# A change to a kernel

A Trainium2 kernel in raw Bass for eight cores. Each change is traced through the code before it is run; then its result is given, and at the end why.

## The inputs

From the reference program:

~~~python
kernel_name = 'mk_prb_d1_jaxref_1024_84a341'
def setup_inputs(seed: int = 0):
    np.random.seed(seed)
    _w = jnp.asarray
    def _L0_attn_setup():
        import jax, jax.numpy as jnp
        import numpy as np
        SCALE = 1024 ** (-0.5)
        key = jax.random.key(seed)
        ks = jax.random.split(key, 5)
        b, s, d = (4, 4096, 1024)
        x = jax.random.normal(ks[0], (b, s, d), dtype=jnp.float32)
        w_std = (2.0 / (d + d)) ** 0.5
        Wq = jax.random.normal(ks[1], (d, d), dtype=jnp.float32) * w_std
        Wk = jax.random.normal(ks[2], (d, d), dtype=jnp.float32) * w_std
        Wv = jax.random.normal(ks[3], (d, d), dtype=jnp.float32) * w_std
        Wr = jax.random.normal(ks[4], (d, d), dtype=jnp.float32) * w_std
        return {'x': x, 'Wq': Wq, 'Wk': Wk, 'Wv': Wv, 'Wr': Wr}
    _L0_attn_in = _L0_attn_setup()
    def _L0_ffn_setup():
        import jax, jax.numpy as jnp
        import numpy as np
        HIDDEN = 1024
        INNER = 4096
        def _weight_quant(w):
            scale = 1.0 / jnp.clip(jnp.mean(jnp.abs(w)), 1e-05)
            wq = jnp.clip(jnp.round(w * scale), -1.0, 1.0) / scale
            return w + jax.lax.stop_gradient(wq - w)
        def _act_quant(x):
            scale = 127.0 / jnp.clip(jnp.max(jnp.abs(x), axis=-1, keepdims=True), 1e-05)
            xq = jnp.clip(jnp.round(x * scale), -128.0, 127.0) / scale
            return x + jax.lax.stop_gradient(xq - x)
        def _bitlinear(x, w):
            return jnp.einsum('bsi,oi->bso', _act_quant(x), _weight_quant(w))
        key = jax.random.key(seed)
        k0, k1, k2, k3 = jax.random.split(key, 4)
        x = jax.random.normal(k0, (4, 2048, HIDDEN), dtype=jnp.float32)
        w_gate = jax.random.normal(k1, (INNER, HIDDEN), dtype=jnp.float32) / np.sqrt(HIDDEN)
        w_up = jax.random.normal(k2, (INNER, HIDDEN), dtype=jnp.float32) / np.sqrt(HIDDEN)
        w_down = jax.random.normal(k3, (HIDDEN, INNER), dtype=jnp.float32) / np.sqrt(INNER)
        return {'x': x, 'w_gate': w_gate, 'w_up': w_up, 'w_down': w_down}
    _L0_ffn_in = _L0_ffn_setup()
    _d = {
        "L0_attn_x": _L0_attn_in["x"],
        "L0_attn_Wq": _L0_attn_in["Wq"],
        "L0_attn_Wk": _L0_attn_in["Wk"],
        "L0_attn_Wv": _L0_attn_in["Wv"],
        "L0_attn_Wr": _L0_attn_in["Wr"],
        "L0_ffn_w_gate": _L0_ffn_in["w_gate"],
        "L0_ffn_w_up": _L0_ffn_in["w_up"],
        "L0_ffn_w_down": _L0_ffn_in["w_down"],
    }
    _x0 = _d["L0_attn_x"]
    _d["L0_attn_x"] = jax.random.normal(jax.random.fold_in(jax.random.key(seed), 1), (16, 2048, 1024), dtype=_x0.dtype)
    del _x0
    return _d
~~~

## The kernel

This version passes the check below. Parts that the changes do not touch are left out, as marked.

~~~python
import numpy as np
import concourse.bass as bass
import concourse.mybir as mybir
from concourse.bass_utils import run_bass_kernel_spmd
from contextlib import ExitStack
F32 = mybir.dt.float32
BF16 = mybir.dt.bfloat16
FP8 = mybir.dt.float8e4
AF = mybir.ActivationFunctionType
ALU = mybir.AluOpType
AX = mybir.AxisListType
B = 2
S = 2048
D = 1024
I = 4096
TP = 128
NTB = S // TP
NT = B * NTB
SCALE = float(D) ** -0.5
EPS = 1e-5
# ... lines 21 to 27 stand in the diff
bn mv ln rstd xn16 tn xnT xnT_st
q q_max q_exp q_rec q_w2 q_sum gq
k p_max p_exp p_rec p_w2 k_sum gk_row gk_mm gk_col
cv_wq cv_wk cv_wv cv_wr wabs ws_red ws_mm ws_mean ws_inv
t_round t_low tern
wp0 wp1 wc0 wc1 wc_st0 wc_st1 wc_ld
xq_ld0 xq_ld1 xc xm xinv xs cgu xr xi tx xiT
gu g h hm hx hinv hs hr hq hq_st
hq_ld0 hq_ld1 th hqT xt_ld0 xt_ld1 xr_ld0 xr_ld1 c z cd d y y_st0 y_st1""".split()
def build_nc():
    nc = bass.Bass("TRN2", target_bir_lowering=False, dynamic_dma_scratch_size=2048)
    x_h = nc.dram_tensor("x", [NT * TP, D], F32, kind="ExternalInput").ap()
    wq_h = nc.dram_tensor("wq", [D, D], F32, kind="ExternalInput").ap()
    wk_h = nc.dram_tensor("wk", [D, D], F32, kind="ExternalInput").ap()
    wvT_h = nc.dram_tensor("wvT", [D, D], F32, kind="ExternalInput").ap()
    wr_h = nc.dram_tensor("wr", [D, D], F32, kind="ExternalInput").ap()
    wgT_h = nc.dram_tensor("wgT", [D, I], F32, kind="ExternalInput").ap()
    wuT_h = nc.dram_tensor("wuT", [D, I], F32, kind="ExternalInput").ap()
    wdT_h = nc.dram_tensor("wdT", [I, D], F32, kind="ExternalInput").ap()
    y_h = nc.dram_tensor("y", [NT * TP, D], F32, kind="ExternalOutput").ap()
    xnT_h = nc.dram_tensor("xnT_s", [NT * TP, D], BF16, kind="Internal").ap()
    hq_h = nc.dram_tensor("hq_s", [NT * TP, I], BF16, kind="Internal").ap()
    wc1_h = nc.dram_tensor("wc1_s", [128, 8 * D], BF16, kind="Internal").ap()
    def sb(name, shape, dtype, off_kb):
        return nc.alloc_sbuf_tensor_at(name, shape, dtype, offset=int(off_kb * KB)).ap()
# ... lines 53 to 62 left out
    wmean = sb("wmean", [128, 4], F32, 4.21875)
    winv = sb("winv", [128, 4], F32, 4.25)
    gkcol = sb("gkcol", [128, 16], F32, 4.28125)
    bnst = cut(sb("bnst", [128, 24], F32, 4.34375), 2, 12)
    hm4 = sb("hm4", [128, 4], F32, 4.4375)
    mv = sb("mv", [128, 2 * NT], F32, 4.46875)
    cgu = sb("cgu", [128, 2 * NT], F32, 4.71875)
    def column(name, i):
        return sb(name, [128, NT], F32, 4.96875 + 0.125 * i)
    lnv, rstd, qneg, qsum, qrec = [column(n, i) for i, n in enumerate(
        ("lnv", "rstd", "qneg", "qsum", "qrec"))]
    pneg, psum_, prec, xmax, xinv, xsc = [column(n, 5 + i) for i, n in enumerate(
        ("pneg", "psum_", "prec", "xmax", "xinv", "xsc"))]
    hmax, hinv, hsc, cdv = [column(n, 11 + i) for i, n in enumerate(
        ("hmax", "hinv", "hsc", "cdv"))]
    wg8 = sb("wg8", [128, 8 * I], FP8, 8.25)
    wu8 = sb("wu8", [128, 8 * I], FP8, 40.25)
    wq_sb = sb("wq_sb", [128, 8 * D], BF16, 40.25)
# ... lines 81 to 87 stand in the diff
    h_sb = sb("h_sb", [128, I], F32, 120.25)
    wk_sb = [sb("wk0_sb", [128, 8 * D], BF16, 136.25), sb("wk1_sb", [128, 8 * D], BF16, 40.25)]
    wc_sb = sb("wc_sb", [128, 8 * D], BF16, 136.25)
    wring = cut(sb("wring", [128, NW * D], F32, 152.25), NW, D)
    xring = cut(sb("xring", [128, 4 * D], F32, 176.25), 4, D)
    tlow = cut(sb("tlow", [128, 2 * D], BF16, 192.25), 2, D)
    junk = sb("junk", [128, D], BF16, 196.25)
    gqbc = cut(sb("gqbc", [128, 2 * D], F32, 198.25), 2, D)
    e_sb = cut(sb("e_sb", [128, 2 * D], F32, 206.25), 2, D)
    w2 = cut(sb("w2", [128, 2 * D], BF16, 214.25), 2, D)
    xc = sb("xc", [128, D], F32, 198.25)
    g_sb = cut(sb("g_sb", [128, 2 * 512], F32, 202.25), 2, 512)
    xi = sb("xi", [128, D], BF16, 206.25)
# ... lines 101 to 103 left out
    hqT_b = sb("hqT_b", [128, I], BF16, 8.25)
    P01 = nc.alloc_psum_tensor("P01", [128, D], F32).ap()
    P23 = nc.alloc_psum_tensor("P23", [128, D], F32).ap()
    P45 = nc.alloc_psum_tensor("P45", [128, D], F32).ap()
# ... lines 108 to 110 left out
    pair = [P01, P23]
# ... lines 112 to 114 left out
    def half(ap, i):
        return ap[:, i * 512:(i + 1) * 512]
    def blk(ap, k):
        return ap[:, k * 128:(k + 1) * 128]
    def col(ap, t):
        return ap[:, t:t + 1]
    def on_slot(n, t):
        return 16 * (t // n + 1)
    def hqT_home(q):
        return hqT_b if q >= NT - LAG and (q - (NT - LAG)) % 2 == 0 else hqT_a
    def piece_order():
        out = [("wq", k) for k in range(8)]
        for t in range(NT):
            out.append(("absg", t))
            if 18 <= t < 26:
                out.append(("wk", t - 18))
        for t in range(NT):
            out.append(("absu", t))
            if 3 <= t < 11:
# ... lines 134 to 149 stand in the diff
    POS = {p: i for i, p in enumerate(PIECES)}
# ... lines 151 to 157 stand in the diff
            return wvT_h[k * 128:(k + 1) * 128, :]
        if kind == "wr":
            return wr_h[(k % 8) * 128:(k % 8 + 1) * 128, :]
# ... lines 161 to 171 stand in the diff
    def piece_at(p):
        i = POS[p]
        return wring[i % NW], "w_ld%d" % (i % NW), 16 * (i // NW + 1)
    with ExitStack() as stack:
        M = {n: stack.enter_context(nc.semaphore(n)) for n in EVENTS}
        block = stack.enter_context(nc.Block())
        def sync_prog(e):
            pos = [0]
            def pieces_through(p):
                while pos[0] <= POS[p]:
                    i = pos[0]
                    if i >= NW:
                        name, value = piece_freed(PIECES[i - NW])
                        e.wait_ge(M[name], value)
                    e.dma_start(out=wring[i % NW], in_=piece_src(PIECES[i])).then_inc(
                        M["w_ld%d" % (i % NW)], 16)
                    pos[0] += 1
# ... lines 189 to 195 left out
            def down_loads(q):
# ... lines 197 to 199 left out
                else:
                    e.wait_ge(M["k_sum"], NT)
                    e.wait_ge(M["wc_st%d" % s], 4 * 16)
                    e.wait_ge(M["xnT_st"], 16 * NT)
                e.dma_start(out=xt[s], in_=xnT_h[rows(q), :]).then_inc(M["xt_ld%d" % s], 16)
                if q >= 2:
                    e.wait_ge(M["y_st%d" % s], on_slot(2, q - 2))
                e.dma_start(out=xring[2 + s], in_=x_h[rows(q), :]).then_inc(M["xr_ld%d" % s], 16)
                e.wait_ge(M["hq_st"], 16 * (q + 1))
                for r in range(4):
                    if 4 * q + r >= 2:
                        e.wait_ge(M["th"], 4 * q + r - 1)
                    e.dma_start(out=hqr[r % 2], in_=hq_h[rows(q), r * D:(r + 1) * D]).then_inc(
                        M["hq_ld%d" % (r % 2)], 16)
# ... lines 214 to 230 stand in the diff
            e.wait_ge(M["y_st1"], 16 * NTB)
        def gpsimd_prog(e):
            e.iota(iotat[:], [[1, 128]], channel_multiplier=-1,
                   allow_small_or_imprecise_dtypes=True).then_inc(M["iota"], 1)
        def vector_prog(e):
            e.memset(ones_b[:], 1.0).then_inc(M["consts"], 1)
            e.memset(ones_f[:], 1.0).then_inc(M["consts"], 1)
            e.memset(epsv[:], EPS).then_inc(M["consts"], 1)
            e.memset(magv[:], MAGIC).then_inc(M["consts"], 1)
            e.wait_ge(M["iota"], 1)
            e.tensor_single_scalar(ident[:], iotat[:], 0.0, ALU.is_equal).then_inc(M["consts"], 1)
            def moments(t):
                xb = xring[t % 4]
                e.wait_ge(M["x_ld%d" % (t % 4)], on_slot(4, t))
                for i in range(2):
                    e.bn_stats(bnst[t % 2][:, 6 * i:6 * i + 6], half(xb, i)).then_inc(M["bn"], 1)
                e.wait_ge(M["bn"], 2 * t + 2)
                e.bn_aggr(mv[:, 2 * t:2 * t + 2], bnst[t % 2]).then_inc(M["mv"], 1)
            def normalise(t):
                e.wait_ge(M["rstd"], t + 1)
                if t >= 2:
                    e.wait_ge(M["tn"], t - 1)
                e.tensor_scalar(xn16[t % 2], xring[t % 4], col(mv, 2 * t), col(rstd, t),
                                ALU.subtract, ALU.mult).then_inc(M["xn16"], 1)
            def to_bf16(p, home, event, scale):
                slot, sem, value = piece_at(p)
                e.wait_ge(M[sem], value)
                e.tensor_scalar_mul(home, slot, scale).then_inc(M[event], 1)
            def query_max(t):
                e.wait_ge(M["q"], t + 1)
                e.reduce_max(col(qneg, t), pair[t % 2][:], axis=AX.X,
                             negate=True).then_inc(M["q_max"], 1)
            def query_weighted(t):
                e.wait_ge(M["q_exp"], t + 1)
                e.reciprocal(col(qrec, t), col(qsum, t)).then_inc(M["q_rec"], 1)
# ... lines 266 to 268 left out
                e.scalar_tensor_tensor(w2[t % 2], pair[t % 2][:], col(qrec, t), e_sb[t % 2],
                                       ALU.mult, ALU.mult).then_inc(M["q_w2"], 1)
            def key_weight(n):
                b, k = divmod(n, 8)
                slot, sem, value = piece_at(("wk", n))
                e.wait_ge(M[sem], value)
                e.wait_ge(M["gq"], b + 1)
                e.tensor_tensor(wk_sb[b][:, k * D:(k + 1) * D], slot, gqbc[b],
                                ALU.mult).then_inc(M["cv_wk"], 1)
            def key_max(t):
                e.wait_ge(M["k"], t + 1)
                e.reduce_max(col(pneg, t), pair[t % 2][:], axis=AX.X,
                             negate=True).then_inc(M["p_max"], 1)
            def key_weighted(t):
                e.wait_ge(M["p_exp"], t + 1)
                e.reciprocal(col(prec, t), col(psum_, t)).then_inc(M["p_rec"], 1)
                e.wait_ge(M["p_rec"], t + 1)
                if t >= 2:
                    e.wait_ge(M["k_sum"], t - 1)
                else:
                    e.wait_ge(M["q_sum"], NT)
                e.scalar_tensor_tensor(w2[t % 2], pair[t % 2][:], col(prec, t), e_sb[t % 2],
                                       ALU.mult, ALU.mult).then_inc(M["p_w2"], 1)
            def weight_sum(i):
                e.wait_ge(M["wabs"], 32 * (i + 1))
                e.reduce_sum(col(wred, i), wsum[:, 32 * i:32 * i + 32],
                             axis=AX.X).then_inc(M["ws_red"], 1)
            def weight_mean(i):
                e.wait_ge(M["ws_mm"], i + 1)
                e.tensor_scalar(col(wmean, i), P7f[:, 0:1], 1.0 / (I * D), 1e-5, ALU.mult,
                                ALU.max).then_inc(M["ws_mean"], 1)
                e.wait_ge(M["ws_mean"], i + 1)
                e.reciprocal(col(winv, i), col(wmean, i)).then_inc(M["ws_inv"], 1)
            def ternary(kind, k):
                n = {"rndg": 0, "rndu": 32, "rndd": 64}[kind] + k
                slot, _, _ = piece_at((kind, k))
                e.wait_ge(M["t_round"], n + 1)
                if n >= 2:
                    e.wait_ge(M["tern"], n - 1)
                e.tensor_scalar(tlow[n % 2], slot, MAGIC, 1.0, ALU.subtract,
                                ALU.min).then_inc(M["t_low"], 1)
                if kind == "rndd":
# ... lines 311 to 317 stand in the diff
                                    saturate=False).then_inc(M["tern"], 1)
            def key_total(b):
                e.wait_ge(M["gk_mm"], b + 1)
                e.tensor_scalar_mul(gkcol[:, 8 * b:8 * b + 8], P6f[:, 0:8],
# ... lines 322 to 342 stand in the diff
            weight_sum(0)
            for t in range(NT):
# ... lines 345 to 373 stand in the diff
                                ALU.subtract, ALU.mult).then_inc(M["xc"], 1)
                e.wait_ge(M["xc"], t + 1)
                e.reduce_max(col(xmax, t), xc[:], axis=AX.X,
                             apply_absolute_value=True).then_inc(M["xm"], 1)
                e.wait_ge(M["xm"], t + 1)
                e.tensor_scalar(col(xinv, t), col(xmax, t), 1e-5, 1.0 / 127.0, ALU.max,
# ... lines 380 to 387 stand in the diff
                e.wait_ge(M["xr"], t + 1)
# ... lines 389 to 412 stand in the diff
                e.scalar_tensor_tensor(h_sb[:, jj * 512:(jj + 1) * 512], half(P23, jj % 2),
                                       col(cgu, 2 * t + 1), g_sb[n % 2], ALU.mult,
                                       ALU.mult).then_inc(M["h"], 1)
                if jj % 2 == 1:
                    r = jj // 2
                    e.wait_ge(M["h"], n + 1)
                    e.reduce_max(hm4[:, r:r + 1], h_sb[:, r * D:(r + 1) * D], axis=AX.X,
                                 apply_absolute_value=True).then_inc(M["hm"], 1)
            def quantise_h(t):
                e.wait_ge(M["hm"], 4 * t + 4)
                e.reduce_max(col(hmax, t), hm4[:], axis=AX.X).then_inc(M["hx"], 1)
                e.wait_ge(M["hx"], t + 1)
                e.tensor_scalar(col(hinv, t), col(hmax, t), 1e-5, 1.0 / 127.0, ALU.max,
                                ALU.mult).then_inc(M["hinv"], 1)
                e.wait_ge(M["hinv"], t + 1)
                e.reciprocal(col(hsc, t), col(hinv, t)).then_inc(M["hs"], 1)
# ... lines 429 to 431 left out
                for r in range(4):
                    hr = h_sb[:, r * D:(r + 1) * D]
                    e.tensor_scalar(hr, hr, col(hsc, t), MAGIC, ALU.mult,
                                    ALU.add).then_inc(M["hr"], 1)
                    e.wait_ge(M["hr"], 4 * t + r + 1)
                    e.tensor_scalar_sub(hq[:, r * D:(r + 1) * D], hr, MAGIC).then_inc(M["hq"], 1)
            def add_rows(q, i):
                if i == 0:
                    e.wait_ge(M["xr_ld%d" % (q % 2)], on_slot(2, q))
                    e.tensor_scalar_mul(col(cdv, q), col(hinv, q), wmean[:, 2:3]).then_inc(M["cd"], 1)
                e.wait_ge(M["c"], 2 * q + i + 1)
                xr = half(xring[2 + q % 2], i)
                e.tensor_tensor(xr, xr, half(P45, i), ALU.add).then_inc(M["z"], 1)
            def add_down(q):
                e.wait_ge(M["cd"], q + 1)
                for i in range(2):
                    e.wait_ge(M["d"], 2 * q + i + 1)
                    e.wait_ge(M["z"], 2 * q + i + 1)
# ... lines 450 to 474 stand in the diff
            for q in range(NT - LAG, NT):
                add_rows(q, 0)
                add_rows(q, 1)
                add_down(q)
        def scalar_prog(e):
            e.preload_act_table_set("natural_log_exp_and_others")
            def x_load(t):
                if t >= 4:
                    e.wait_ge(M["xn16"], t - 3)
                e.dma_start(out=xring[t % 4], in_=x_h[rows(t), :]).then_inc(
                    M["x_ld%d" % (t % 4)], 16)
            def inv_std(t):
                e.wait_ge(M["mv"], t + 1)
                e.activation(col(lnv, t), col(mv, 2 * t + 1), AF.Ln,
                             bias=epsv[:, 0:1]).then_inc(M["ln"], 1)
                e.wait_ge(M["ln"], t + 1)
                e.activation(col(rstd, t), col(lnv, t), AF.Exp, scale=-0.5).then_inc(M["rstd"], 1)
            def rows_out(t):
                e.wait_ge(M["tn"], t + 1)
                e.copy(xnT[t], tbank[t % 2][:]).then_inc(M["xnT"], 1)
            def rows_store(t):
                e.wait_ge(M["xnT"], t + 1)
                e.dma_start(out=xnT_h[rows(t), :], in_=xnT[t]).then_inc(M["xnT_st"], 16)
            def query_exp(t):
# ... lines 499 to 501 left out
                e.activation(e_sb[t % 2], pair[t % 2][:], AF.Exp, bias=col(qneg, t),
                             accum_out=col(qsum, t)).then_inc(M["q_exp"], 1)
            def key_exp(t):
                e.wait_ge(M["p_max"], t + 1)
                if t >= 2:
                    e.wait_ge(M["p_w2"], t - 1)
                e.activation(e_sb[t % 2], pair[t % 2][:], AF.Exp, bias=col(pneg, t),
                             accum_out=col(psum_, t)).then_inc(M["p_exp"], 1)
            def query_total(b):
                e.wait_ge(M["q_sum"], NTB * (b + 1))
                e.copy(gqbc[b], P45[:]).then_inc(M["gq"], 1)
            def key_row(b):
                e.wait_ge(M["k_sum"], NTB * (b + 1))
                e.copy(gqbc[b][0:1, :], P45[0:1, :]).then_inc(M["gk_row"], 1)
            def sum_abs(n):
                slot, sem, value = piece_at((("absg", "absu", "absd")[n // 32], n % 32))
                e.wait_ge(M[sem], value)
                if n:
                    e.wait_ge(M["wabs"], n)
                e.activation(junk[:], slot, AF.Abs, accum_out=col(wsum, n)).then_inc(M["wabs"], 1)
            def round_piece(n):
                i = n // 32
                slot, sem, value = piece_at((("rndg", "rndu", "rndd")[i], n % 32))
                e.wait_ge(M["ws_inv"], i + 1)
# ... lines 526 to 549 stand in the diff
                    query_total(1)
                if t == 17:
                    key_row(0)
                key_exp(t)
                sum_abs(32 + t)
# ... lines 555 to 568 stand in the diff
                    e.wait_ge(M["gu"], 8 * (t - 1))
                e.copy(xiT[t % 2], P7[:]).then_inc(M["xiT"], 1)
            def silu(t, jj):
                n = 8 * t + jj
                e.wait_ge(M["gu"], n + 1)
                if n >= 2:
                    e.wait_ge(M["h"], n - 1)
                e.activation(g_sb[n % 2], half(P01, jj % 2), AF.Silu,
                             scale=col(cgu, 2 * t)).then_inc(M["g"], 1)
            def hqT_out(q, r):
                e.wait_ge(M["th"], 4 * q + r + 1)
                if q:
                    e.wait_ge(M["d"], 2 * q if q < NT - LAG else 2 * (q - 1))
                e.copy(hqT_home(q)[:, r * D:(r + 1) * D], P6[:]).then_inc(M["hqT"], 1)
            def hq_store(t):
                e.wait_ge(M["hq"], 4 * t + 4)
                e.dma_start(out=hq_h[rows(t), :], in_=hq[:]).then_inc(M["hq_st"], 16)
            def y_store(q):
                e.wait_ge(M["y"], 2 * q + 2)
                e.dma_start(out=y_h[rows(q), :], in_=xring[2 + q % 2]).then_inc(
                    M["y_st%d" % (q % 2)], 16)
# ... lines 590 to 600 stand in the diff
                        hq_store(t - 1)
                    if jj == 2 and q >= 1:
# ... lines 603 to 617 stand in the diff
                    hqT_out(q, r)
                y_store(q - 1)
            y_store(NT - 1)
        def tensor_prog(e):
            e.wait_ge(M["consts"], NCONST)
            def turned(bank, of, event):
                for k in range(8):
                    inst = e.transpose(blk(bank, k), blk(of, k), ident[:])
                inst.then_inc(M[event], 1)
            def turn_rows(t):
                e.wait_ge(M["xn16"], t + 1)
                if t >= 2:
                    e.wait_ge(M["xnT"], t - 1)
# ... lines 631 to 636 stand in the diff
                                        start=(k == 0), stop=(k == 7))
                inst.then_inc(M[event], 1)
            def query(t):
                e.wait_ge(M["xnT"], t + 1)
                if t >= 2:
                    e.wait_ge(M["q_w2"], t - 1)
                project(t, wq_sb, "q")
            def key(t):
                e.wait_ge(M["p_w2"] if t >= 2 else M["q_w2"], t - 1 if t >= 2 else NT - 1 + t)
                if t % NTB == 0:
                    e.wait_ge(M["cv_wk"], 8 * (t // NTB + 1))
                project(t, wk_sb[t // NTB], "k")
            def total(t, event):
                for i in range(2):
                    inst = e.matmul(half(P45, i), ones_b[:], half(w2[t % 2], i),
                                    start=(t % NTB == 0), stop=(t % NTB == NTB - 1))
                inst.then_inc(M[event], 1)
# ... lines 654 to 658 left out
            def key_sum(t):
                e.wait_ge(M["p_w2"], t + 1)
                if t == 0:
                    e.wait_ge(M["gq"], 2)
                if t == NTB:
                    e.wait_ge(M["gk_row"], 1)
                total(t, "k_sum")
            def weight_total(i):
                e.wait_ge(M["ws_red"], i + 1)
                e.matmul(P7f[:, 0:1], ones_f[:], col(wred, i), start=True,
                         stop=True).then_inc(M["ws_mm"], 1)
            def key_column(b):
                e.wait_ge(M["gk_row"], b + 1)
                for k in range(8):
                    inst = e.matmul(P6f[:, k:k + 1], blk(gqbc[b], k)[0:1, :], ones_f[0:1, 0:1],
# ... lines 674 to 684 stand in the diff
                key(t)
                if t == 0:
                    query_sum(NT - 1)
                else:
                    key_sum(t - 1)
                if t == 1:
                    weight_total(0)
                if t == 18:
                    key_column(0)
# ... lines 694 to 725 stand in the diff
                for k in range(8):
                    c = k * I + jj * 512
                    e.matmul(half(P01, jj % 2), blk(xiT[t % 2], k), wg8[:, c:c + 512],
                             start=(k == 0), stop=(k == 7))
                    inst = e.matmul(half(P23, jj % 2), blk(xiT[t % 2], k), wu8[:, c:c + 512],
                                    start=(k == 0), stop=(k == 7))
                inst.then_inc(M["gu"], 1)
            def turn_hidden(q, r):
                e.wait_ge(M["hq_ld%d" % (r % 2)], 16 * (2 * q + r // 2 + 1))
                if 4 * q + r:
                    e.wait_ge(M["hqT"], 4 * q + r)
                turned(P6, hqr[r % 2], "th")
            def rows_times_joint(q, i):
# ... lines 739 to 744 left out
                for k in range(8):
                    c = k * D + i * 512
                    inst = e.matmul(half(P45, i), blk(xt[q % 2], k), wc_sb[:, c:c + 512],
                                    start=(k == 0), stop=(k == 7))
                inst.then_inc(M["c"], 1)
            def down(q, turn_next):
                e.wait_ge(M["hqT"], 4 * q + 4)
                home = hqT_home(q)
                for i in range(2):
                    e.wait_ge(M["z"], 2 * q + i + 1)
                    for k in range(32):
                        c = k * D + i * 512
                        inst = e.matmul(half(P45, i), blk(home, k), wd8[:, c:c + 512],
                                        start=(k == 0), stop=(k == 31))
                        if k == 31:
                            inst.then_inc(M["d"], 1)
# ... lines 761 to 773 stand in the diff
                    if jj == 4 and t + 1 < NT:
                        turn_xi(t + 1)
                    if q >= 0 and jj in (5, 6):
                        rows_times_joint(q, jj - 5)
                if q == 0:
                    e.wait_ge(M["tern"], 96)
                if q >= 0:
                    down(q, t == NT - 1)
            for q in range(NT - LAG, NT):
                rows_times_joint(q, 0)
                rows_times_joint(q, 1)
                down(q, q + 1 < NT)
# ... lines 786 to 792 left out
def kernel(L0_attn_x, L0_attn_Wq, L0_attn_Wk, L0_attn_Wv, L0_attn_Wr,
           L0_ffn_w_gate, L0_ffn_w_up, L0_ffn_w_down):
    x = np.ascontiguousarray(np.asarray(L0_attn_x, dtype=np.float32))
    wq = np.ascontiguousarray(np.asarray(L0_attn_Wq, dtype=np.float32))
    wk = np.ascontiguousarray(np.asarray(L0_attn_Wk, dtype=np.float32))
    wvT = np.ascontiguousarray(np.asarray(L0_attn_Wv, dtype=np.float32).T)
    wr = np.ascontiguousarray(np.asarray(L0_attn_Wr, dtype=np.float32))
# ... lines 800 to 802 left out
    if not _NC_CACHE:
        _NC_CACHE.append(build_nc())
    nc = _NC_CACHE[0]
    in_maps = []
    for c in range(8):
        in_maps.append({
            "x": np.ascontiguousarray(x[2 * c:2 * c + 2].reshape(NT * TP, D)),
            "wq": wq, "wk": wk, "wvT": wvT, "wr": wr,
# ... lines 811 to 815 left out
~~~

## The check

Each version is built for the chip and then run in the instruction-level simulator with its race detector on. The run must end, and the outputs must be finite and agree with the reference within bounds. A version can fail by a data race, a semaphore race, a deadlock, NaN or inf, wrong values, a read of memory that it has not written, or a refusal by the build. The simulator fills memory that was never written with NaN and refuses most reads of bytes that still belong to an earlier tile.

## Change 1, to the kernel above

~~~diff
--- before.py
+++ after.py
@@ -21,7 +21,7 @@
 KB = 1024
 MAGIC = 1.5 * 2.0 ** 23
 NW = 6
-LAG = 5
+LAG = 9
 NCONST = 5
 EVENTS = """iota consts
 x_ld0 x_ld1 x_ld2 x_ld3 w_ld0 w_ld1 w_ld2 w_ld3 w_ld4 w_ld5
@@ -81,7 +81,7 @@
     xn16 = cut(sb("xn16", [128, 2 * D], BF16, 56.25), 2, D)
     xnT = cut(sb("xnT", [128, NT * D], BF16, 72.25), NT, D)
     wvT_sb = sb("wvT_sb", [128, 8 * D], BF16, 72.25)
-    wr_sb = [sb("wr0_sb", [128, 8 * D], BF16, 88.25), sb("wr1_sb", [128, 8 * D], BF16, 104.25)]
+    wr_sb = sb("wr_sb", [128, 8 * D], BF16, 88.25)
     wd8 = sb("wd8", [128, 32 * D], FP8, 72.25)
     hqT_a = sb("hqT_a", [128, I], BF16, 104.25)
     hq = sb("hq", [128, I], BF16, 112.25)
@@ -134,16 +134,15 @@
                 out.append(("wk", t + 5))
             if t >= 2:
                 out.append(("rndg", t - 2))
-            if 17 <= t < 25:
-                out.append(("wv", t - 17))
-            if 24 <= t:
-                out.append(("wr", t - 24))
-        out += [("rndg", 30), ("rndg", 31)] + [("rndu", k) for k in range(8)]
-        out += [("wr", 8 + k) for k in range(8)]
-        for m in range(8):
-            out.append(("wq2", m))
-            out += [("rndu", 8 + 3 * m + i) for i in range(3)]
-        out += [("absd", k) for k in range(32)]
+        out += [("rndg", 30), ("rndg", 31)] + [("rndu", k) for k in range(32)]
+        for jj in range(8):
+            out += [("wv", jj), ("wr", jj), ("absd", jj)]
+        for b in range(2):
+            for jj in range(8):
+                out += [("wq2", 8 * b + jj), ("absd", 8 + 16 * b + jj)]
+            if b == 0:
+                for jj in range(8):
+                    out += [("wr", 8 + jj), ("absd", 16 + jj)]
         out += [("rndd", k) for k in range(32)]
         return out
     PIECES = piece_order()
@@ -151,7 +150,7 @@
     def piece_src(p):
         kind, k = p
         if kind in ("wq", "wq2"):
-            return wq_h[k * 128:(k + 1) * 128, :]
+            return wq_h[(k % 8) * 128:(k % 8 + 1) * 128, :]
         if kind == "wk":
             return wk_h[(k % 8) * 128:(k % 8 + 1) * 128, :]
         if kind == "wv":
@@ -161,11 +160,11 @@
         if kind in ("absd", "rndd"):
             return wdT_h[k * 128:(k + 1) * 128, :]
         w = wgT_h if kind in ("absg", "rndg") else wuT_h
-        return w[(k // 4) * 128:(k // 4 + 1) * 128, (k % 4) * D:(k % 4 + 1) * D]
+        return w[(k % 8) * 128:(k % 8 + 1) * 128, (k // 8) * D:(k // 8 + 1) * D]
     def piece_freed(p):
         kind, k = p
         return {"wq": ("cv_wq", k + 1), "wk": ("cv_wk", k + 1), "wv": ("cv_wv", k + 1),
-                "wr": ("cv_wr", k + 1), "wq2": ("wc1", 2 * k + 2),
+                "wr": ("cv_wr", k + 1), "wq2": ("wc%d" % (k // 8), 2 * (k % 8) + 2),
                 "absg": ("wabs", k + 1), "absu": ("wabs", 32 + k + 1), "absd": ("wabs", 64 + k + 1),
                 "rndg": ("t_low", k + 1), "rndu": ("t_low", 32 + k + 1),
                 "rndd": ("t_low", 64 + k + 1)}[kind]
@@ -214,17 +213,17 @@
                 if q == NTB - 1:
                     e.wait_ge(M["c"], 2 * NTB)
                     e.dma_start(out=wc_sb[:], in_=wc1_h[:, :]).then_inc(M["wc_ld"], 16)
-            pieces_through(("wr", 15))
+            pieces_through(("absu", 8))
             x_again(0)
             x_again(1)
             pieces_through(("rndu", 31))
             for t in range(NT + LAG):
                 if t + 2 < NT:
                     x_again(t + 2)
-                if t < 2:
-                    pieces_through(("absd", 16 * t + 15))
-                elif t < 5:
-                    pieces_through(("rndd", min(31, 11 * (t - 2) + 10)))
+                if 1 <= t < 5:
+                    pieces_through(("absd", 8 * t - 1))
+                elif 5 <= t < 9:
+                    pieces_through(("rndd", 8 * (t - 5) + 7))
                 if t >= LAG:
                     down_loads(t - LAG)
             e.wait_ge(M["y_st0"], 16 * NTB)
@@ -311,7 +310,7 @@
                     home = wd8[:, k * D:(k + 1) * D]
                 else:
                     w8 = wg8 if kind == "rndg" else wu8
-                    c = (k // 4) * I + (k % 4) * D
+                    c = (k % 8) * I + (k // 8) * D
                     home = w8[:, c:c + D]
                 e.wait_ge(M["t_low"], n + 1)
                 e.tensor_scalar_max(home, tlow[n % 2], -1.0,
@@ -322,21 +321,25 @@
                                     1.0 / SCALE).then_inc(M["gk_col"], 1)
                 e.wait_ge(M["gk_col"], b + 1)
             def value_out(n):
-                b, k = divmod(n, 8)
-                to_bf16(("wr", n), wr_sb[b][:, k * D:(k + 1) * D], "cv_wr", col(gkcol, n))
+                k = n % 8
+                to_bf16(("wr", n), wr_sb[:, k * D:(k + 1) * D], "cv_wr", col(gkcol, n))
             moments(0)
             normalise(0)
             moments(1)
+            for k in range(4):
+                to_bf16(("wq", k), wq_sb[:, k * D:(k + 1) * D], "cv_wq", SCALE)
             normalise(1)
-            for k in range(8):
+            moments(2)
+            for k in range(4, 8):
                 to_bf16(("wq", k), wq_sb[:, k * D:(k + 1) * D], "cv_wq", SCALE)
-            moments(2)
+            normalise(2)
+            moments(3)
             for t in range(NT):
                 query_max(t)
                 if t + 3 < NT:
-                    moments(t + 3)
-                if t + 2 < NT:
-                    normalise(t + 2)
+                    normalise(t + 3)
+                if t + 4 < NT:
+                    moments(t + 4)
                 query_weighted(t)
                 if 18 <= t < 26:
                     key_weight(t - 18)
@@ -345,29 +348,13 @@
                 key_max(t)
                 if t == 1:
                     weight_mean(0)
+                if t >= 3:
+                    ternary("rndg", t - 3)
+                key_weighted(t)
                 if 3 <= t < 11:
                     key_weight(t + 5)
-                if t >= 3:
-                    ternary("rndg", t - 3)
                 if t == 19:
                     key_total(0)
-                if t == 17:
-                    e.wait_ge(M["xnT_st"], 16 * NT)
-                if 17 <= t < 25:
-                    k = t - 17
-                    to_bf16(("wv", k), wvT_sb[:, k * D:(k + 1) * D], "cv_wv", 1.0)
-                if 24 <= t:
-                    value_out(t - 24)
-                key_weighted(t)
-            weight_sum(1)
-            for k in (29, 30, 31):
-                ternary("rndg", k)
-            weight_mean(1)
-            for k in range(8):
-                ternary("rndu", k)
-            key_total(1)
-            for n in range(8, 16):
-                value_out(n)
             def quantise_x(t):
                 e.wait_ge(M["xq_ld%d" % (t % 2)], on_slot(2, t))
                 e.tensor_scalar(xc[:], xring[t % 2], col(mv, 2 * t), col(rstd, t),
@@ -380,8 +367,6 @@
                                 ALU.mult).then_inc(M["xinv"], 1)
                 e.wait_ge(M["xinv"], t + 1)
                 e.reciprocal(col(xsc, t), col(xinv, t)).then_inc(M["xs"], 1)
-                e.tensor_scalar_mul(cgu[:, 2 * t:2 * t + 2], wmean[:, 0:2],
-                                    col(xinv, t)).then_inc(M["cgu"], 1)
                 e.wait_ge(M["xs"], t + 1)
                 e.tensor_scalar(xc[:], xc[:], col(xsc, t), MAGIC, ALU.mult,
                                 ALU.add).then_inc(M["xr"], 1)
@@ -389,24 +374,29 @@
                 if t:
                     e.wait_ge(M["tx"], t)
                 e.tensor_scalar_sub(xi[:], xc[:], MAGIC).then_inc(M["xi"], 1)
-            for m in range(8):
-                slot, sem, value = piece_at(("wq2", m))
+            def row_scales(t):
+                e.tensor_scalar_mul(cgu[:, 2 * t:2 * t + 2], wmean[:, 0:2],
+                                    col(xinv, t)).then_inc(M["cgu"], 1)
+            def joint_out(b, m):
+                slot, sem, value = piece_at(("wq2", 8 * b + m))
                 e.wait_ge(M[sem], value)
-                e.wait_ge(M["wp0"], m + 1)
-                for i in range(2):
-                    c = m * D + i * 512
-                    e.tensor_tensor(wc_sb[:, c:c + 512], half(slot, i), half(P01, i),
-                                    ALU.add).then_inc(M["wc0"], 1)
-                e.wait_ge(M["wp1"], m + 1)
-                if m >= 2:
+                if b == 1 and m >= 2:
                     e.wait_ge(M["wc_st%d" % (m % 2)], on_slot(2, m - 2))
                 for i in range(2):
-                    e.tensor_tensor(half(w2[m % 2], i), half(slot, i), half(P23, i),
-                                    ALU.add).then_inc(M["wc1"], 1)
-                for i in range(3):
-                    ternary("rndu", 8 + 3 * m + i)
-                if m == 5:
-                    quantise_x(0)
+                    home = wc_sb[:, m * D:(m + 1) * D] if b == 0 else w2[m % 2]
+                    e.wait_ge(M["wp%d" % b], 2 * m + i + 1)
+                    e.tensor_tensor(half(home, i), half(slot, i), half(P45, i),
+                                    ALU.add).then_inc(M["wc%d" % b], 1)
+            weight_sum(1)
+            e.wait_ge(M["xnT_st"], 16 * NT)
+            quantise_x(0)
+            weight_mean(1)
+            row_scales(0)
+            for k in (29, 30, 31):
+                ternary("rndg", k)
+            key_total(1)
+            for k in range(8):
+                ternary("rndu", k)
             def hidden(t, jj):
                 n = 8 * t + jj
                 e.wait_ge(M["g"], n + 1)
@@ -450,25 +440,29 @@
                     xr = half(xring[2 + q % 2], i)
                     e.scalar_tensor_tensor(xr, half(P45, i), col(cdv, q), xr, ALU.mult,
                                            ALU.add).then_inc(M["y"], 1)
-            rnd = [0]
             for t in range(NT):
                 q = t - LAG
-                if t == 2:
-                    weight_sum(2)
                 for jj in range(8):
+                    step = 8 * t + jj
                     hidden(t, jj)
-                    if jj == 1:
-                        if t == 2:
-                            weight_mean(2)
-                        if t + 1 < NT:
-                            quantise_x(t + 1)
+                    if jj == 1 and t + 1 < NT:
+                        quantise_x(t + 1)
+                        row_scales(t + 1)
+                    if t == 0 and jj < 6:
+                        for k in range(4):
+                            ternary("rndu", 8 + 4 * jj + k)
+                    if t in (1, 3):
+                        value_out(4 * (t - 1) + jj)
+                    if t in (2, 4):
+                        joint_out(t // 2 - 1, jj)
+                    if step == 39:
+                        weight_sum(2)
+                    if step == 40:
+                        weight_mean(2)
+                    if 42 <= step < 74:
+                        ternary("rndd", step - 42)
                     if q >= 0 and jj in (5, 6):
                         add_rows(q, jj - 5)
-                    if 2 <= t < 5 and jj >= 2:
-                        for _ in range(2):
-                            if rnd[0] < min(32, 11 * (t - 1)):
-                                ternary("rndd", rnd[0])
-                                rnd[0] += 1
                 quantise_h(t)
                 if q >= 0:
                     add_down(q)
@@ -526,24 +520,37 @@
                 e.wait_ge(M[sem], value)
                 e.activation(slot, slot, AF.Identity, scale=col(winv, i),
                              bias=magv[:, 0:1]).then_inc(M["t_round"], 1)
+            def value_in(k):
+                slot, sem, value = piece_at(("wv", k))
+                e.wait_ge(M[sem], value)
+                e.copy(wvT_sb[:, k * D:(k + 1) * D], slot).then_inc(M["cv_wv"], 1)
+            def joint_store(m):
+                e.wait_ge(M["wc1"], 2 * m + 2)
+                e.dma_start(out=wc1_h[:, m * D:(m + 1) * D], in_=w2[m % 2]).then_inc(
+                    M["wc_st%d" % (m % 2)], 16)
             for t in range(4):
                 x_load(t)
             e.wait_ge(M["consts"], NCONST)
-            for t in range(3):
-                inv_std(t)
-                if t < 2:
-                    rows_out(t)
+            inv_std(0)
+            inv_std(1)
+            rows_out(0)
+            x_load(4)
+            inv_std(2)
+            rows_out(1)
+            x_load(5)
+            inv_std(3)
+            x_load(6)
             for t in range(NT):
                 if t == 17:
                     query_total(0)
                 query_exp(t)
-                if t + 3 < NT:
-                    inv_std(t + 3)
                 if t + 2 < NT:
                     rows_out(t + 2)
+                if t + 7 < NT:
+                    x_load(t + 7)
+                if t + 4 < NT:
+                    inv_std(t + 4)
                 sum_abs(t)
-                if t + 4 < NT:
-                    x_load(t + 4)
                 rows_store(t)
             for t in range(NT):
                 if t == 1:
@@ -555,14 +562,8 @@
                 if t >= 2:
                     round_piece(t - 2)
             key_row(1)
-            for n in range(30, 40):
-                round_piece(n)
-            for m in range(8):
-                for i in range(3):
-                    round_piece(40 + 3 * m + i)
-                e.wait_ge(M["wc1"], 2 * m + 2)
-                e.dma_start(out=wc1_h[:, m * D:(m + 1) * D], in_=w2[m % 2]).then_inc(
-                    M["wc_st%d" % (m % 2)], 16)
+            round_piece(30)
+            round_piece(31)
             def xi_out(t):
                 e.wait_ge(M["tx"], t + 1)
                 if t >= 2:
@@ -590,11 +591,16 @@
             e.wait_ge(M["cgu"], 1)
             e.preload_act_table_set("silu_and_others")
             xi_out(0)
-            done = [0, 0]
+            for k in range(8):
+                round_piece(32 + k)
             for t in range(NT):
                 q = t - LAG
                 for jj in range(8):
+                    step = 8 * t + jj
                     silu(t, jj)
+                    if t == 0 and jj < 6:
+                        for k in range(4):
+                            round_piece(40 + 4 * jj + k)
                     if q >= 0 and jj < 4:
                         hqT_out(q, jj)
                     if jj == 1 and t:
@@ -603,15 +609,16 @@
                         y_store(q - 1)
                     if jj == 4 and t + 1 < NT:
                         xi_out(t + 1)
-                    if t < 2:
-                        for _ in range(2):
-                            sum_abs(64 + done[0])
-                            done[0] += 1
-                    if 2 <= t < 5 and jj >= 1:
-                        for _ in range(2):
-                            if done[1] < min(32, 11 * (t - 1)):
-                                round_piece(64 + done[1])
-                                done[1] += 1
+                    if t == 1:
+                        value_in(jj)
+                    if 1 <= t < 5:
+                        sum_abs(64 + 8 * (t - 1) + jj)
+                    if t == 4 and jj:
+                        joint_store(jj - 1)
+                    if step == 40:
+                        joint_store(7)
+                    if 41 <= step < 73:
+                        round_piece(64 + step - 41)
             hq_store(NT - 1)
             for q in range(NT - LAG, NT):
                 for r in range(4):
@@ -631,6 +638,8 @@
                 turned(tbank[t % 2], xn16[t % 2], "tn")
             def project(t, w, event):
                 for k in range(8):
+                    if event == "q" and t == 0:
+                        e.wait_ge(M["cv_wq"], k + 1)
                     for i in range(2):
                         c = k * D + i * 512
                         inst = e.matmul(half(pair[t % 2], i), blk(xnT[t], k), w[:, c:c + 512],
@@ -674,11 +683,11 @@
                                     start=True, stop=True)
                 inst.then_inc(M["gk_mm"], 1)
             turn_rows(0)
-            e.wait_ge(M["cv_wq"], 8)
+            turn_rows(1)
             for t in range(NT):
-                if t + 1 < NT:
-                    turn_rows(t + 1)
                 query(t)
+                if t + 2 < NT:
+                    turn_rows(t + 2)
                 if t:
                     query_sum(t - 1)
             for t in range(NT):
@@ -694,32 +703,35 @@
             key_sum(NT - 1)
             weight_total(1)
             key_column(1)
-            e.wait_ge(M["cv_wv"], 8)
-            for m in range(8):
-                for b in range(2):
+            def joint(b, m):
+                if m == 0:
+                    e.wait_ge(M["cv_wv"], 8)
                     e.wait_ge(M["cv_wr"], 8 * (b + 1))
+                    e.wait_ge(M["gk_row"], 2)
+                for i in range(2):
                     if m:
-                        e.wait_ge(M["wc%d" % b], 2 * m)
-                    else:
-                        e.wait_ge(M["p_w2"], NT - 1 + b)
-                    for i in range(2):
-                        for k in range(8):
-                            c = k * D + i * 512
-                            inst = e.matmul(half(pair[b], i),
-                                            wvT_sb[:, k * D + m * 128:k * D + (m + 1) * 128],
-                                            wr_sb[b][:, c:c + 512], start=(k == 0), stop=(k == 7))
+                        e.wait_ge(M["wc%d" % b], 2 * m - 1 + i)
+                    elif b:
+                        e.wait_ge(M["wc0"], 15 + i)
+                    for k in range(8):
+                        c = k * D + i * 512
+                        inst = e.matmul(half(P45, i),
+                                        wvT_sb[:, k * D + m * 128:k * D + (m + 1) * 128],
+                                        wr_sb[:, c:c + 512], start=(k == 0), stop=(k == 7))
                     inst.then_inc(M["wp%d" % b], 1)
             def turn_xi(t):
                 e.wait_ge(M["xi"], t + 1)
                 if t:
                     e.wait_ge(M["xiT"], t)
-                if t <= 3:
-                    e.wait_ge(M["ws_mean"], 3 if t == 3 else 2)
+                if t in (0, 6):
+                    e.wait_ge(M["ws_mean"], 2 if t == 0 else 3)
                 turned(P7, xi, "tx")
             def gate_up(t, jj):
                 n = 8 * t + jj
                 if jj == 0:
                     e.wait_ge(M["xiT"], t + 1)
+                if t == 0 and jj % 2 == 0:
+                    e.wait_ge(M["tern"], 40 + 4 * jj)
                 if n >= 2:
                     e.wait_ge(M["g"], n - 1)
                     e.wait_ge(M["h"], n - 1)
@@ -761,13 +773,13 @@
                         if turn_next and k % 16 == 15:
                             turn_hidden(q + 1, 2 * i + k // 16)
             turn_xi(0)
-            e.wait_ge(M["tern"], 64)
-            e.wait_ge(M["wc1"], 16)
             for t in range(NT):
                 q = t - LAG
                 for jj in range(8):
                     gate_up(t, jj)
-                    if t == 2 and jj == 0:
+                    if t in (2, 4):
+                        joint(t // 2 - 1, jj)
+                    if t == 5 and jj == 0:
                         weight_total(2)
                     if q >= 0 and jj < 4:
                         turn_hidden(q, jj)
~~~

### Trace

1. Hunks, in order.
 - `LAG` goes from 5 to 9, and `wr_sb` becomes one 16 KiB buffer at 88.25.
 - The ring order after the rndg pieces changes, `wq2` gets 16 pieces, and wg/wu pieces become column-major in `piece_src` and `ternary`.
 - `piece_freed` maps `wq2` to wc0 or wc1, and sync issues pieces at other points.
 - Vector: wq conversion is split, normalise/moments run one tile further ahead, `row_scales` leaves `quantise_x`, and `joint_out` and `value_out` move into the t loop.
 - Scalar: `value_in`, `joint_store`, round_piece and x_load move.
 - Tensor: `turn_rows` runs two ahead, `joint` moves to P45 at t = 2 and 4, and the up-front `tern` 64 and `wc1` 16 waits go.

2. Start-up, a possible cycle. Scalar runs inv_std(0), inv_std(1), rows_out(0), x_load(4), inv_std(2), rows_out(1), x_load(5), inv_std(3), x_load(6).
 - Vector runs moments 0, normalise 0, moments 1, wq 0-3, normalise 1, moments 2, wq 4-7, normalise 2, moments 3. rstd 3 needs mv 3, which is moments(2), already past. x_load(6) needs xn16 ≥ 3, which is normalise(2).
 - Trip t = 0: normalise(3) needs rstd 4 and tn 2, and `turn_rows(1)` precedes query(0) on the tensor queue. rows_out(2) needs tn 3; turn_rows(2) follows query(0) and needs xn16 3, already met. x_load(7) needs xn16 4.
 - Middle trip t: vector normalise(t+3) needs tn ≥ t+2, from turn_rows(t+1), queued before query(t). x_load(t+7) overwrites the slot of normalise(t+3) and waits `xn16` ≥ t+4. Last trips are guarded by `< NT`.
 - query(0) waits `cv_wq` k+1 for every k, so all of wq_sb is covered. No cycle.

3. Key phase. Vector at t runs ternary rndg t-3, which needs scalar's round_piece(t-3) from scalar trip t-1. key_weight(t+5) now follows key_weighted(t).
 - Ring window at t = 5: absu5, wk10, rndg3; absu5's slot was absu3, and wk10's was wk8, freed at vector trip 3. Each predecessor is released at an earlier trip, so the ring advances.

4. x_again(0) moved to just after absu 8. The body of `x_again` is left out. Is xring[0] free anyway?
 - absu8 waits absu6 freed, `wabs` ≥ 39, which is scalar key trip 6. That is after query_exp(31), which needs q_max 32, issued on vector after normalise(28) and (29). Ordered even without the unseen wait.

5. Entering the FFN. Vector: weight_sum(1), `xnT_st` wait, quantise_x(0), weight_mean(1), row_scales(0), rndg 29-31, key_total(1), rndu 0-7.
 - xc lies over gqbc[0]. Its last tensor read, key_column(0), was waited through gk_mm 1 in key_total(0) at t = 19. xi lies over e_sb[0], last read by vector's key_weighted(30). g_sb lies over gqbc[1], read by key_column(1); silu(0,0) waits gu 1, later on the tensor queue.
 - Scalar does rounds 30 and 31, then waits cgu 1, then xi_out(0), rounds 32-39. Vector's cgu precedes its ternary waits. Tensor needs gk_row 2 from key_row(1), queued before those. No cycle.

6. `row_scales(t+1)` now follows xi, so does silu(t+1,0) still see cgu?
 - xi no longer proves it. silu at n = 8t+8 waits `h` ≥ 8t+7, which is hidden(t,6); vector issued row_scales(t+1) at jj = 1, and the Trainium skill's TensorE page calls VectorE strict FIFO. For t = 0 the `cgu` 1 wait stands.

7. Weight layout. Source rows (k%8), columns (k//8)·D; home (k%8)·I + (k//8)·D, which agree.
 - gate_up(0,jj) waits `tern` ≥ 40+4jj at even jj: 40 is rndu 0-7, 48 is 0-15, 64 is all. Vector does rndu 8-15 at jj 0 and 1, before hidden(2), while scalar rounds them after silu(0) and silu(1). jj 6 needs 24-31, done at jj 4 and 5. rndg's 32 are included.
 - With `wc1` 16 gone, P01/P23 reuse rests on `tern` 40, after key_weighted(31), which itself follows key_exp(31).

8. Overlays. wvT_sb covers xnT 0-7 and wr_sb xnT 8-15. value_in runs on scalar: is it after the row stores? Scalar waited cgu 1, which vector raised after `xnT_st` 512. value_out is on vector after the same wait.
 - value_out(8) at step 24 overwrites wr_sb; joint_out(0,7) at step 23 waited wp0 16, so its last reader is done. rndd into wd8 starts at step 42, after wp1 16 at step 39.
 - wc_sb lies over wk0_sb, finished long before step 16. w2 was last read by key_sum(31), waited by scalar's key_row(1) and ahead on the tensor queue of wp1.

9. P45. joint(0,0) waits gk_row 2, so key_row(1)'s read is done. For m, half i waits wc_b ≥ 2m-1+i: m = 1 needs 1 then 2, exactly the reads of half 0 then half 1. joint(1,0) waits wc0 15 and 16. wp rises per half, and joint_out waits 2m+i+1.
 - rows_times_joint(0,0) at step 77 follows gate_up's `h` ≥ 76, after joint_out(1,7) on vector. Its own waits are left out. Each joint_out has one PSUM input.

10. Ring against loop. t = 1 consumes wv, wr, absd 0-7; t = 2 wq2 0-7, absd 8-15; t = 3 wr 8-15, absd 16-23; t = 4 wq2 8-15, absd 24-31, matching the order.
 - wr8 waits wq2 5, wc0 12, step 21. x_again(4) needs quantise_x(2), step 9, if its unseen wait is of that kind. rndd31 issues after rndd25, step 67, so down_loads(0) is reached before turn_hidden(0,0) at step 72 can starve.
 - joint_out(1,2) waits wc_st0 16; joint_store(0) sits at scalar step 33. The last, joint_store(7), at step 40 waits wc1 16.

11. weight_sum(2) at step 39 waits wabs 96; scalar's sum_abs(95) precedes joint_store(6) there. weight_total(2) writes P7f at step 40, after gate_up(5,0) waited xiT 6, so xi_out(5)'s read is over. turn_xi(6) waits ws_mean 3. Rounds 64-95 run at steps 41-72, ternary at 42-73, and `tern` 96 is waited at the end of t = 9.

12. LAG 9. hqT_b first serves q = 23; turn_hidden(23) follows gate_up(31,7) on the tensor queue, so wg8 is dead. q = 24 uses hqT_a after d ≥ 46, which is down(22). q = 25 waits 48. xt and hqr offsets are left out; `wc_st` 64 still precedes their first loads.

13. No fault is met on the printed lines. The riskiest new access is cgu read by silu after the reorder, closed by `e.wait_ge(M["h"], n - 1)`; next is joint on P45, closed by `2 * m - 1 + i`. What remains is the left-out waits. The forecast is a pass.

Verdict before the run: it passes the check (chance of passing: 85 in 100).

### Result

The version passed the check. It also gave the right result on a Trainium2 chip.

## Why change 1 passed

A near version failed with a data race:

~~~text
RaceCondition: Single-core race (core 0)
WRITE(h_sb_83) without proper synchronization with prior op READ(xnT_77) that updates xnT_st to 400, but this WRITE only waited on xnT_st >= 384. The prior op is SDMA packets on HWDGE queue of Activation (qActDynamicHW) engines 0,1,2,3,4,5,6,7,8,9,10,11,12,13,14,15 (#56 on engine 0).
Prior Instruction I-5191 : ACT DMACopy out=[dt.bfloat16@xnT_s_set+3145728:[[1024, 128], [1, 1024]]] in=[dt.bfloat16@xnT_77_set+24576:[[32768, 128], [1, 1024]]] queue=qActDynamicHW mode=Copy oob_is_err=True cce_op=AluOpType.bypass single_packet=False ant_dge_precooked=True  update:S[xnT_st]+=16
[cut]
~~~

From that version to this one:

~~~diff
--- before.py
+++ after.py
@@ -389,4 +389,5 @@
                                     ALU.add).then_inc(M["wc%d" % b], 1)
             weight_sum(1)
+            e.wait_ge(M["xnT_st"], 16 * NT)
             quantise_x(0)
             weight_mean(1)
~~~

The easiest place to break is `h_sb`. It starts at 120.25 KiB and `xnT` at 72.25, so its 16 KiB lie over `xnT` tiles 24 to 31, whose `rows_store` DMAs may still be reading. The change removes the vector engine's old wait, `if t == 17: e.wait_ge(M["xnT_st"], 16 * NT)`, which protected the earlier kernel. It puts `e.wait_ge(M["xnT_st"], 16 * NT)` back before `quantise_x(0)`. `hidden`, the vector code that writes `h_sb`, comes later in that queue, so all 512 counts have arrived first.

The near version lacks this line. Its message shows a DMA reading `xnT_77` at element 24576, which is tile 24 (24 × 1024), with its completion raising `xnT_st` to 400. Only 384, the stores of tiles 0 to 23, had been waited for. Tile 24 is 48 KiB into `xnT`, exactly the first bytes of `h_sb`. The writing instruction is not named; it is likely the `scalar_tensor_tensor` of `hidden(0,0)`. Where the 384 comes from is not printed.

The deciding rule, from the DMA page, is that a DMA has finished only once its full completion count has arrived. The buffer offsets come from the code.

The trace in hindsight. The forecast was right. Steps 5 and 8 came nearest the decision: step 5 lists the `xnT_st` wait, and step 8 uses its 512 for "wvT_sb covers xnT 0-7 and wr_sb xnT 8-15". The trace never placed `h_sb` over tiles 24 to 31, the overlay on which the near version fails, and step 13 ranked `cgu` riskiest instead. So the right line was seen but only part of its work.

Steps 4, 9, 10 and 12 touch left-out lines (`x_again`, `rows_times_joint`, `down_loads`, buffer offsets). The pass settles those doubts for the simulator, and the reported chip run gave the right result.

To carry over. When a change removes or moves a wait on a DMA store's semaphore, list every buffer that shares the stored buffer's bytes, and check that the first writer of each still comes after the full count, not only the buffers named beside the old wait.
